# A change to a kernel

A Trainium2 kernel in raw Bass. Each change is traced through the code before it is run; then its result is given, and at the end why.

## The inputs

From the reference program:

~~~python
kernel_name = 'mk_prb_d1_jaxref_r8_8e6943'
~~~

The reference program's inputs, by name, type and shape:

~~~text
L0_attn_x: float32 [2, 1024, 128]
L0_attn_wq: float32 [1024, 128]
L0_attn_w_kv_down: float32 [64, 128]
L0_attn_w_k_up: float32 [1024, 64]
L0_attn_w_v_up: float32 [1024, 64]
L0_attn_wo: float32 [128, 1024]
L0_ffn_gate_weight: float32 [16, 128]
L0_ffn_expert_up: float32 [16, 128, 64]
L0_ffn_expert_down: float32 [16, 64, 128]
L0_ffn_shared_up: float32 [128, 256]
L0_ffn_shared_down: float32 [256, 128]
~~~

## The kernel

This version passes the check below. Parts that the changes do not touch are left out, as marked.

~~~python
from contextlib import ExitStack
import numpy as np
import concourse.bass as bass
from concourse import mybir
f32 = mybir.dt.float32
f32r = mybir.dt.float32r
bf16 = mybir.dt.bfloat16
ALU = mybir.AluOpType
ACT = mybir.ActivationFunctionType
AX = mybir.AxisListType
P = 128
B, S, D = 2, 1024, 128
HEADS, HD, LAT = 16, 64, 64
TILES = B * S // P
QB = S // P
QUADS = HEADS // 4
UNITS = B * QUADS
HALF = HD // 2
E, EI, SI = 16, 64, 256
CH = (E * EI + SI) // P
ECH = E * EI // P
GROUPS, TOPG, TOPK = 4, 2, 4
SCALING = 2.5
EPS = 1e-5
TB = 512
LONG, SHORT = [7, 6, 5, 4], [0, 1, 2, 3]
RING = 8
LAG = 3
SLOTS = LAG + 1
PAIRS = 2
GRPS = 4 * PAIRS * UNITS
FAST = 7
SLOW = QB + 1 - FAST
def unit_of(k):
    return k // 8
def pair_of(k):
    return k % 8 // 4
def blocks_of(k, r):
    return (LONG if r < 2 else SHORT)[k % 4] + 1
def ring_col(k, r):
    return k % RING * 4 + r
QW = S // 4
PIECES = 8
EARLY = [6, 5]
LATER = sum(EARLY)
def early_pieces(w, k):
    return [sum(EARLY[:w]) + k] if k < EARLY[w] else []
def pieces_at(k):
    return [k + LATER] if 0 <= k < PIECES * UNITS - LATER else []
def quarter(e):
    return slice(e % 4 * QW, e % 4 * QW + QW)
def rope_bank(e):
    return 6 + e % 2 if e < LATER else 7
PAD = E // 2
BLOCKS = B * S // TB
PASSES, PASS_CH, DOWN_LAG = B * S // (2 * TB), 2 * ECH, 2
STACK = 16 * 4
SWAPS = 4 * 16
RING4 = 4
def block_kernel(nc, x, wq, w_down, w_kup, w_vup, wo, gate, e_up, e_down, s_up, s_down,
                 c_rope, c_ident, c_mask, c_sel, c_lower, out):
    ctx = ExitStack()
    with ctx:
        def sb(name, shape, dt, into=ctx):
            return into.enter_context(nc.sbuf_tensor(name, shape, dt))
        def sem(name):
            return ctx.enter_context(nc.semaphore(name))
        acc = sb("acc", [P, TILES, P], f32)
        rope = sb("rope", [P, 2, S], f32)
        xT = sb("xT", [P, B * S], f32)
        lT = sb("lT", [P, B * S], f32r)
        wqT = sb("wqT", [P, 2 * QUADS, P], f32)
        wkT = sb("wkT", [P, 2 * QUADS, 2, P], f32r)
        lat = sb("lat", [P, TILES, LAT], f32)
        latp = sb("latp", [P, TILES, LAT], f32)
        mix = sb("mix", [P, HEADS // 2, P], f32)
        ident = sb("ident", [P, P], f32)
        identb = sb("identb", [P, P], bf16)
        mask = sb("mask", [P, S], bf16)
        prod = sb("prod", [P, 2, 2, 2, QW], f32)
# ... lines 81 to 85 left out
        first = ExitStack()
# ... lines 87 to 90 left out
        roped = [roped0, sb("roped1", [P, 2, 2, S], f32)]
        early = ExitStack()
        with early:
            hid_shared = sb("hid_shared", [P, 2, CH - ECH, TB], f32, early)
            shared_out = sb("shared_out", [P, TILES, P], f32, early)
            top8 = sb("top8", [P, TILES, 8], f32, early)
            prefix = sb("prefix", [P, 2, TILES, PAD + E], f32, early)
            wk_raw = sb("wk_raw", [P, 2 * QUADS, 2, LAT], f32, early)
            wv_raw = sb("wv_raw", [P, HEADS // 2, LAT], f32, early)
            woT = sb("woT", [P, HEADS // 2, P], f32, early)
            comb3 = sb("comb3", [P, TILES, P], bf16, early)
            sel_raw = sb("sel_raw", [P, ECH * P], f32, early)
            lower = sb("lower", [P, E, E], f32, early)
            mask_raw = sb("mask_raw", [P, P], f32, early)
            gate_raw = sb("gate_raw", [E, D], f32, early)
            tokenT = sb("tokenT", [P, LAT + E], f32, early)
            wd_raw = sb("wd_raw", [P, D], f32, early)
            wdT = sb("wdT", [P, P], f32, early)
            stats = sb("stats", [P, TILES, 6], f32, early)
            mv = sb("mv", [P, TILES, 2], f32, early)
            std = sb("std", [P, 4, TILES], f32, early)
            route = sb("route", [P, 8, TILES * E], f32, early)
            hid = sb("hid", [P, ECH, TB], f32, early)
            up = sb("up", [P, CH * P], f32, early)
            down = sb("down", [P, CH, P], f32, early)
            sel = sb("sel", [P, ECH, P], bf16, early)
            cT = sb("cT", [P, B * S], bf16, early)
        prob = [[sb(f"prob{s}{a}", [P, (QB + 1) * P], f32) for a in range(2)] for s in range(2)]
        zig = [sb(f"zig{s}", [P, 4, 2, FAST, 32], f32) for s in range(RING4)]
        fastT = [sb(f"fastT{s}", [P, 4, 2, FAST, 32], f32) for s in range(RING4)]
        slowT = [sb(f"slowT{s}", [P, 2, SLOW, P], f32) for s in range(SLOTS)]
        oT = [sb(f"oT{s}", [P, 2 * P], f32) for s in range(2)]
        scaled = [sb(f"scaled{s}", [P, 2, 2, P], f32) for s in range(2)]
        ps = ctx.enter_context(nc.psum_tensor("ps", [P, 8, TB], f32))
        def long_ps(a):
            return ps[:, 2 * a:2 * a + 2, :].rearrange("p a n -> p (a n)")
        def row_ps(k, r):
            width = blocks_of(k, r) * P
            return long_ps(r)[:, 0:width] if r < 2 else ps[:, r - 2, 0:width]
        def row_sb(k, r):
            lo = 0 if r < 2 else blocks_of(k, 0) * P
            return prob[k % 2][r % 2][:, lo:lo + blocks_of(k, r) * P]
        def packed_blocks(k):
            return [(r, kb) for r in (0, 2) for kb in range(blocks_of(k, r))]
        def halves(bank, t):
            return ps[:, bank, :].rearrange("p (g h t j) -> p t g h j", g=2, h=4, t=2)[:, t]
        def quad_rows(weights, t):
            return weights.rearrange("p (g t) (h j) -> p t g h j", t=2, h=4)[:, t]
        in_ident, in_consts, in_small, in_wq, in_wk, in_wv, in_rope, in_exp = map(
            sem, "in_ident in_consts in_small in_wq in_wk in_wv in_rope in_exp".split())
        in_x = [sem("in_x0"), sem("in_x1")]
        zeroed, ln_var, ln_std, ln_done, dve_own = map(sem, "zeroed ln_var ln_std ln_done dve_own".split())
        wk_twice, consts_cast, first_pe, first_act, first_dve = map(
            sem, "wk_twice consts_cast first_pe first_act first_dve".split())
        comb_done, combT_pe, combT_done = map(sem, "comb_done combT_pe combT_done".split())
        up_pe, silu_act, gated, down_pe, added, shared_up, shared_act, shared_down, shared_out_done = map(
            sem, "up_pe silu_act gated down_pe added shared_up shared_act shared_down shared_out_done".split())
        long_done, short_done, max_done, exp_done, rden_done = map(
            sem, "long_done short_done max_done exp_done rden_done".split())
        slow_pe, slow_act, zig_done, pv_done, o_done, proj_pe, scaled_done, ad_done = map(
            sem, "slow_pe slow_act zig_done pv_done o_done proj_pe scaled_done ad_done".split())
        rope_pe, rope_dve, rot_done, stored = map(sem, "rope_pe rope_dve rot_done stored".split())
        in_fast = [sem(f"in_fast{s}") for s in range(RING4)]
        in_latp = sem("in_latp")
        in_first = [sem("in_first0"), sem("in_first1")]
        in_qk = [sem("in_qk0"), sem("in_qk1")]
        block = ctx.enter_context(nc.Block())
        @block.sync
        def _(sp):
            x_tiles = x.rearrange("b (i p) d -> p (b i) d", p=P)
            for half in range(2):
                tiles = slice(QB * half, QB * half + QB)
                sp.dma_start(acc[:, tiles, :], x_tiles[:, tiles, :]).then_inc(in_x[half], 16)
            sp.dma_start(wk_raw[:, :, 0, :], w_kup.rearrange("(c p) l -> p c l", p=P)).then_inc(in_wk, 16)
            sp.dma_start(lower[:], c_lower).then_inc(in_consts, 16)
            sp.dma_start(mask_raw[:], c_mask).then_inc(in_consts, 16)
            sp.dma_start(sel_raw[:], c_sel).then_inc(in_consts, 16)
            sp.dma_start(down[:, 0:ECH, :], e_down.rearrange("(c f) i h -> (f i) c h", f=2)).then_inc(in_exp, 16)
            sp.dma_start(down[:, ECH:, :], s_down.rearrange("(c p) h -> p c h", p=P)).then_inc(in_exp, 16)
            sp.dma_start(up[:, E * EI:], s_up).then_inc(in_exp, 16)
            sp.dma_start(up[:, 0:E * EI].rearrange("p (e i) -> p e i", i=EI),
                         e_up.rearrange("e h i -> h e i")).then_inc(in_exp, 16)
            sp.dma_start(rope[:], c_rope).then_inc(in_rope, 16)
            def stack(n, p):
                for a in range(2):
                    for t in range(2):
                        head, at = 2 * p + a, HD * a + HALF * t
                        sp.dma_start(qk[p][at:at + HALF, :, :],
                                     roped[n % 2][HALF * head:HALF * head + HALF, :, t, :]).then_inc(in_first[p], 16)
            def exchange(k):
                s = k % RING4
                sp.wait_ge(zig_done, 2 * k + 2)
                if k >= RING4:
                    sp.wait_ge(pv_done, k - RING4 + 1)
                for qi in range(4):
                    sp.dma_start(fastT[s][:, qi], zig[s][32 * qi:32 * qi + 32]).then_inc(in_fast[s], 16)
            sp.wait_ge(first_act, 11)
            for c in range(4):
                sp.dma_start(latp[bass.ds(c, 32, step=4)], lat[32 * c:32 * c + 32]).then_inc(in_latp, 16)
            sp.wait_ge(rot_done, PIECES)
            for p in range(PAIRS):
                stack(0, p)
            out_tiles = out.rearrange("b (i p) d -> p (b i) d", p=P)
            def stack_half(n, p, q):
                for a in range(2):
                    for t in range(2):
                        head, at = 2 * p + a, HD * a + HALF * t
                        sp.dma_start(qk[p][at:at + HALF, q, :],
                                     roped[n % 2][HALF * head:HALF * head + HALF, q, t, :]).then_inc(in_qk[p], 16)
            for k in range(GRPS):
                exchange(k)
                n = unit_of(k + 6)
                if (k + 6) % 8 == 0 and 1 <= n < UNITS:
                    sp.wait_ge(short_done, 2 * (8 * n - 4))
                    sp.wait_ge(rot_done, PIECES * n + 4)
                    stack_half(n, 0, 0)
                n = unit_of(k + 4)
                if (k + 4) % 8 == 0 and 1 <= n < UNITS:
                    sp.wait_ge(rot_done, PIECES * (n + 1))
                    stack_half(n, 0, 1)
                n = unit_of(k + 2)
                if (k + 2) % 8 == 0 and 1 <= n < UNITS:
                    sp.wait_ge(short_done, 2 * 8 * n)
                    stack_half(n, 1, 0)
                if k % 8 == 0 and 1 <= unit_of(k) < UNITS:
# ... lines 216 to 228 left out
        def _(pe):
            def done(ins):
                ins.then_inc(first_pe, 1)
# ... lines 232 to 274 left out
                done(last)
            def rotary(e):
                n, z = e // PIECES, e % PIECES
                tokens = bass.ds(n // QUADS * S + z % 4 * QW, QW)
                for t in range(2):
                    to = ps[:, rope_bank(e), t * QW:(t + 1) * QW]
                    w = 2 * (n % QUADS) + t
                    if z < 4:
                        last = nc.tensor.matmul(to, wqT[:, w, :], xT[:, tokens], start=True, stop=True)
                    else:
                        nc.tensor.matmul(to, wkT[:, w, 0, :], lT[:, tokens], start=True, stop=False)
                        last = nc.tensor.matmul(to, wkT[:, w, 1, :], lT[:, tokens], start=False, stop=True)
                last.then_inc(rope_pe, 1)
            pe.wait_ge(in_exp, 64)
            for b in range(BLOCKS + 1):
# ... lines 290 to 319 left out
            pe.wait_ge(combT_done, 1)
            pe.wait_ge(shared_out_done, BLOCKS)
            def scores(k, r, chunk):
                p, width = pair_of(k), blocks_of(k, r) * P
                rows = slice(width - P, width)
                lo, hi = chunk * TB, min(chunk * TB + TB, width)
                ended = hi == width
                for a in range(2):
                    half = slice(HD * a, HD * a + HD)
                    to = long_ps(a)[:, lo:hi] if r == 0 else ps[:, a, lo:hi]
                    mm = nc.tensor.matmul(to, qk[p][half, 0, rows], qk[p][half, 1, lo:hi], start=True, stop=True)
                    if ended:
                        mm.then_inc(long_done if r == 0 else short_done, 1)
            def long_scores(k):
                if k:
                    pe.wait_ge(max_done, 4 * k)
                if k % 4 == 0:
                    n, p = unit_of(k), pair_of(k)
                    if n:
                        pe.wait_ge(in_qk[p], 2 * STACK * n)
                    else:
                        pe.wait_ge(in_first[p], STACK)
                for chunk in range(2):
                    scores(k, 0, chunk)
            def short_scores(k):
                pe.wait_ge(max_done, 4 * k + 1)
                scores(k, 2, 0)
            def turn_slow(k):
                pe.wait_ge(exp_done, 4 * k + 4)
                if k:
                    pe.wait_ge(slow_act, k)
                else:
                    pe.wait_ge(added, 2 * BLOCKS)
                for a in range(2):
                    for n in range(SLOW):
                        at = FAST + n
                        last = nc.tensor.transpose(ps[:, 4, (SLOW * a + n) * P:(SLOW * a + n + 1) * P],
                                                   prob[k % 2][a][:, at * P:(at + 1) * P], ident[:])
                last.then_inc(slow_pe, 1)
            def products(k):
                s, first = k % RING4, QB * (unit_of(k) // QUADS)
                pe.wait_ge(slow_act, k + 1)
                pe.wait_ge(in_fast[s], SWAPS * (k // RING4 + 1))
                if k == 0:
                    pe.wait_ge(in_latp, 64)
                if k:
                    pe.wait_ge(o_done, k)
                for at, (r, kb) in enumerate(packed_blocks(k)):
                    for a in range(2):
                        to = ps[HD * a:HD * a + HD, 6, (r // 2) * P:(r // 2 + 1) * P]
                        if at < FAST:
                            values, probs = latp, fastT[s][:, :, a, at, :]
                        else:
                            values, probs = lat, slowT[k % SLOTS][:, a, at - FAST, :]
                        last = nc.tensor.matmul(to, values[:, first + kb, :], probs, start=(at == 0),
                                                stop=(at == QB))
                last.then_inc(pv_done, 1)
            def project(k):
                m0 = unit_of(k) % QUADS * 2 + pair_of(k)
                pe.wait_ge(o_done, k + 1)
                pe.wait_ge(rope_dve, min(k + LAG + 1 + LATER, PIECES * UNITS))
                if k:
                    pe.wait_ge(scaled_done, 4 * k)
                for c in range(2):
                    for a in range(2):
                        half = slice(HD * a, HD * a + HD)
                        last = nc.tensor.matmul(ps[:, 7 - 2 * a, c * P:(c + 1) * P],
                                                oT[k % 2][half, c * P:(c + 1) * P], mix[half, m0, :],
                                                start=True, stop=True)
                        if c == 1:
                            last.then_inc(proj_pe, 1)
            for w in range(PASSES):
                for k in range(PASS_CH + DOWN_LAG):
# ... lines 393 to 406 left out
                    for e in early_pieces(w, k):
                        if e >= 2:
                            pe.wait_ge(rope_dve, e - 1)
                        rotary(e)
                    d = k - DOWN_LAG
                    if d >= 0:
                        c = d % ECH
                        pe.wait_ge(gated, w * PASS_CH + d + 1)
                        if d == 0:
                            pe.wait_ge(added, w * 2 + BLOCKS)
                        for i in range(TB // P):
                            last = nc.tensor.matmul(ps[:, 4 + d // ECH, i * P:(i + 1) * P],
                                                    hid[:, c, i * P:(i + 1) * P], down[:, c, :],
                                                    start=(c == 0 and i == 0), stop=(c == ECH - 1 and i == TB // P - 1))
                        last.then_inc(down_pe, 1)
            for k in range(-1, GRPS + LAG + 1):
                if 0 <= k and k + 1 < GRPS:
                    long_scores(k + 1)
                if k >= LAG + 1:
                    project(k - LAG - 1)
                if 0 <= k < GRPS:
                    turn_slow(k)
                if k + 1 < GRPS:
                    short_scores(k + 1)
                for e in pieces_at(k):
                    if k >= LAG + 1:
                        pe.wait_ge(scaled_done, 4 * (k - LAG - 1) + 2)
                    pe.wait_ge(rope_dve, e)
                    rotary(e)
                if LAG <= k < GRPS + LAG:
                    products(k - LAG)
        @block.scalar
        def _(act):
            def copy(dst, src, scale=1.0):
                return nc.scalar.activation(dst, src, ACT.Copy, scale=scale)
            def copied(ins):
                ins.then_inc(first_act, 1)
            def bank4(bank):
                return ps[:, bank, :].rearrange("p (c n) -> p c n", c=4)
            act.dma_start(ident[:], c_ident).then_inc(in_ident, 16)
            for half in range(2):
                act.dma_start(wd_raw[LAT * half:LAT * half + LAT, :], w_down).then_inc(in_small, 16)
            act.dma_start(gate_raw[:], gate).then_inc(in_small, 16)
            act.dma_start(wq_raw[:], wq.rearrange("(c p) d -> p c d", p=P)).then_inc(in_wq, 16)
            act.dma_start(wo_raw[:].rearrange("p c r -> p (c r)"), wo).then_inc(in_wv, 16)
            act.dma_start(wv_raw[:], w_vup.rearrange("(c p) l -> p c l", p=P)).then_inc(in_wv, 16)
            act.wait_ge(ln_var, 1)
            nc.scalar.activation(std[:, 1, :], std[:, 0, :], ACT.Sqrt).then_inc(ln_std, 1)
            act.wait_ge(first_pe, 1)
            copy(wdT[:], ps[:, 0, 0:P])
            copy(tokenT[:, 0:LAT], ps[:, 0, 0:LAT])
            copied(copy(tokenT[:, LAT:], ps[:, 0, P:P + E]))
            for half in range(2):
                act.wait_ge(first_pe, 2 + half)
                for t in range(2):
                    last = copy(quad_rows(wqT[:, 4 * half:4 * half + 4, :], t), halves(1 + half, t), HD ** -0.5)
# ... lines 463 to 485 left out
            for b in range(BLOCKS + 1):
# ... lines 487 to 498 left out
                if b:
                    act.wait_ge(shared_down, b)
                    copy(shared_out[:, 4 * b - 4:4 * b, :], bank4(3 + (b - 1) % 2)).then_inc(shared_out_done, 1)
            for w in range(PASSES):
                for k in range(PASS_CH):
                    act.wait_ge(up_pe, w * PASS_CH + k + 1)
                    if w * PASS_CH + k >= ECH:
                        act.wait_ge(down_pe, w * PASS_CH + k - ECH + 1)
                    nc.scalar.activation(hid[:, k % ECH, :], ps[:, k % 2, :], ACT.Silu).then_inc(silu_act, 1)
            def copy_output(k):
                act.wait_ge(pv_done, k + 1)
                if k >= 2:
                    act.wait_ge(proj_pe, 2 * (k - 1))
                copy(oT[k % 2][:], ps[:, 6, 0:2 * P]).then_inc(o_done, 1)
            def scale_rows(k):
                act.wait_ge(rden_done, k + 1)
                if k >= 2:
                    act.wait_ge(ad_done, 2 * (k - 1))
                for a in range(2):
                    act.wait_ge(proj_pe, 2 * k + a + 1)
                    for c in range(2):
                        col = ring_col(k, 2 * c + a)
                        copy(scaled[k % 2][:, a, 1 - c, :], ps[:, 7 - 2 * a, c * P:(c + 1) * P],
                             rden[:, col:col + 1]).then_inc(scaled_done, 1)
            def softmax_exp(k, r):
                col = ring_col(k, r)
                act.wait_ge(max_done, 4 * k + r + 1)
                row = row_sb(k, r)
                nc.scalar.activation(row, row, ACT.Exp, bias=negmax[:, col:col + 1], scale=-1.0,
                                     accum_out=den[:, col:col + 1]).then_inc(exp_done, 1)
            def copy_slow(k):
                act.wait_ge(slow_pe, k + 1)
                if k >= SLOTS:
                    act.wait_ge(pv_done, k - SLOTS + 1)
                copy(slowT[k % SLOTS][:], ps[:, 4, :].rearrange("p (a c n) -> p a c n", a=2, c=SLOW)).then_inc(slow_act, 1)
            for k in range(-1, GRPS + LAG + 1):
                if k >= LAG + 1:
                    scale_rows(k - LAG - 1)
                if k + 1 < GRPS:
                    softmax_exp(k + 1, 0)
                    softmax_exp(k + 1, 1)
                if 0 <= k < GRPS:
                    copy_slow(k)
                if LAG <= k < GRPS + LAG:
                    copy_output(k - LAG)
                if k + 1 < GRPS:
                    softmax_exp(k + 1, 2)
                    softmax_exp(k + 1, 3)
        @block.vector
        def _(dve):
            own = [0]
            def then(ins):
                own[0] += 1
                ins.then_inc(dve_own, 1)
                dve.wait_ge(dve_own, own[0])
            for i in range(TILES):
                if i % QB == 0:
                    dve.wait_ge(in_x[i // QB], 16)
                last = nc.vector.bn_stats(stats[:, i, :], acc[:, i, :])
            then(last)
            for i in range(TILES):
                last = nc.vector.bn_aggr(mv[:, i, :], stats[:, i, :])
            then(last)
            nc.vector.tensor_scalar(std[:, 0, :], mv[:, :, 1], EPS, None, ALU.add).then_inc(ln_var, 1)
            dve.wait_ge(ln_std, 1)
            then(nc.vector.reciprocal(std[:, 2, :], std[:, 1, :]))
            then(nc.vector.tensor_tensor(std[:, 3, :], std[:, 0, :], std[:, 2, :], ALU.mult))
# ... lines 566 to 568 left out
            for i in range(TILES):
                nc.vector.tensor_scalar(xn[:, i, :], acc[:, i, :], mv[:, i, 0:1], std[:, 0, i:i + 1],
                                        ALU.subtract, ALU.mult).then_inc(ln_done, 1)
            for half in range(2):
                dve.wait_ge(first_act, 4 + half)
                for t in range(2):
                    hi = quad_rows(wkT[:, 4 * half:4 * half + 4, 0, :].bitcast(f32), t)
# ... lines 576 to 578 left out
            def turn(e):
                if e >= 2:
                    dve.wait_ge(rot_done, e - 1)
                dve.wait_ge(rope_pe, e + 1)
                halves_ = ps[:, rope_bank(e), :].rearrange("p (t n) -> p t n", t=2)
                nc.vector.tensor_tensor(prod[:, e % 2], halves_.unsqueeze(2).broadcast_to([P, 2, 2, QW]),
                                        rope[:, :, quarter(e)].unsqueeze(1).broadcast_to([P, 2, 2, QW]),
                                        ALU.mult).then_inc(rope_dve, 1)
            dve.wait_ge(first_act, 10)
            G = TILES * GROUPS
            r_ = [route[:, n, :] for n in range(8)]
            then(nc.vector.tensor_scalar(r_[1], r_[0], 1.0, None, ALU.add))
            then(nc.vector.reciprocal(r_[2], r_[1]))
            four = r_[2].rearrange("p (g a b) -> p g a b", a=2, b=2)
# ... lines 593 to 604 left out
            def ranks(vals, n, over, ties, low_n, result):
                v = vals.rearrange("p (t e) -> p t e", e=n)
                other = v.unsqueeze(2).broadcast_to([P, TILES, n, n])
                this = v.unsqueeze(3).broadcast_to([P, TILES, n, n])
                nc.vector.tensor_tensor(over, other, this, ALU.is_gt)
                then(nc.vector.tensor_tensor(ties, other, this, ALU.is_equal))
                then(nc.vector.tensor_tensor(ties, ties, low_n.unsqueeze(1).broadcast_to([P, TILES, n, n]), ALU.mult))
                then(nc.vector.tensor_tensor(over, over, ties, ALU.add))
                then(nc.vector.tensor_reduce(result.rearrange("p (t e) -> p t e", e=n), over, AX.X, ALU.add))
# ... lines 614 to 651 left out
            for part in range(3):
                to = comb3[:, :, 32 * part:32 * part + E]
                left = rest.rearrange("p (t e) -> p t e", e=E)
                if part == 2:
                    nc.vector.tensor_copy(to, left).then_inc(comb_done, 1)
                else:
                    then(nc.vector.tensor_copy(to, left))
# ... lines 659 to 661 left out
            def add_down(w, block_):
                dve.wait_ge(added, BLOCKS)
                dve.wait_ge(down_pe, w * PASS_CH + (block_ + 1) * ECH)
                rows = acc[:, bass.ds(w * (2 * TB // P) + block_ * (TB // P), TB // P), :]
                nc.vector.tensor_tensor(rows, rows, ps[:, 4 + block_, :].rearrange("p (c n) -> p c n", c=4),
                                        ALU.add).then_inc(added, 1)
            for c, bank in enumerate((7, 0, 1, 2)):
                dve.wait_ge(first_act, 12 + c)
                rows, cols = slice(LAT, 2 * LAT), slice(c * TB, (c + 1) * TB)
                nc.vector.tensor_tensor(lT[rows, cols], ps[rows, bank, :], lT[rows, cols].bitcast(f32),
                                        ALU.subtract).then_inc(first_dve, 1)
            dve.wait_ge(in_rope, 16)
            def row_max(k, r):
                col, width = ring_col(k, r), blocks_of(k, r) * P
                if r < 2:
                    dve.wait_ge(long_done, 2 * k + r + 1)
                else:
                    dve.wait_ge(short_done, 2 * k + r - 1)
                if k >= 2:
                    dve.wait_ge(slow_pe, k - 1)
                    dve.wait_ge(zig_done, 2 * (k - 2) + r % 2 + 1)
                nc.vector.tensor_tensor_reduce(row_sb(k, r), row_ps(k, r), mask[:, S - width:], -1.0, 3e38,
                                               ALU.add, ALU.min,
                                               accum_out=negmax[:, col:col + 1]).then_inc(max_done, 1)
            def reciprocals(k):
                cols = slice(ring_col(k, 0), ring_col(k, 0) + 4)
                dve.wait_ge(exp_done, 4 * k + 4)
                nc.vector.reciprocal(rden[:, cols], den[:, cols]).then_inc(rden_done, 1)
            def turn_fast(k, a):
                dve.wait_ge(exp_done, 4 * k + a + 3)
                if k >= RING4:
                    dve.wait_ge(in_fast[k % RING4], SWAPS * (k // RING4))
                nc.vector.transpose(zig[k % RING4][:, :, a].rearrange("p c b n -> p b c n"),
                                    prob[k % 2][a][:, 0:FAST * P].rearrange("p (b c n) -> p b c n", b=FAST, c=4))\
                    .then_inc(zig_done, 1)
            for w in range(PASSES):
                for k in range(PASS_CH):
                    dve.wait_ge(silu_act, w * PASS_CH + k + 1)
                    nc.vector.tensor_tensor(hid[:, k % ECH, :], hid[:, k % ECH, :], ps[:, 2 + k % 2, :],
                                            ALU.mult).then_inc(gated, 1)
                    for e in early_pieces(w, k):
                        turn(e)
# ... lines 704 to 707 left out
                    row_max(0, 1)
                add_down(w, 1)
            for k in range(-1, GRPS):
                if 0 <= k and k + 1 < GRPS:
                    row_max(k + 1, 0)
                    row_max(k + 1, 1)
                if k + 1 < GRPS:
                    row_max(k + 1, 2)
                    row_max(k + 1, 3)
                for e in pieces_at(k):
                    turn(e)
                if k >= 0:
                    turn_fast(k, 0)
                    turn_fast(k, 1)
                    reciprocals(k)
        @block.gpsimd
        def _(pool):
            pool.wait_ge(in_wk, 16)
            nc.gpsimd.tensor_copy(wk_raw[:, :, 1, :], wk_raw[:, :, 0, :]).then_inc(wk_twice, 1)
            nc.gpsimd.memset(comb3[:], 0.0)
            nc.gpsimd.memset(prefix[:, :, :, 0:PAD], 0.0).then_inc(zeroed, 1)
            pool.wait_ge(in_ident, 16)
            nc.gpsimd.tensor_copy(identb[:], ident[:]).then_inc(consts_cast, 1)
            pool.wait_ge(in_consts, 16 * 3)
            nc.gpsimd.memset(mask[:, 0:S - P], 0.0)
            nc.gpsimd.tensor_copy(mask[:, S - P:], mask_raw[:]).then_inc(consts_cast, 1)
            nc.gpsimd.tensor_copy(sel[:].rearrange("p c n -> p (c n)"), sel_raw[:]).then_inc(consts_cast, 1)
            for b in range(BLOCKS):
                pool.wait_ge(shared_out_done, b + 1)
                rows = acc[:, 4 * b:4 * b + 4, :]
                nc.gpsimd.tensor_tensor(rows, rows, shared_out[:, 4 * b:4 * b + 4, :], ALU.add).then_inc(added, 1)
            def rotate(e):
                n, z = e // PIECES, e % PIECES
                pool.wait_ge(rope_dve, e + 1)
                if n >= 2 and z == 0:
                    for p in range(PAIRS):
                        if n == 2:
                            pool.wait_ge(in_first[p], STACK)
                        else:
                            pool.wait_ge(in_qk[p], 2 * STACK * (n - 2))
                x1, x2 = prod[:, e % 2, 0], prod[:, e % 2, 1]
                to = roped[n % 2][:, z // 4, :, quarter(e)]
                nc.gpsimd.tensor_tensor(to[:, 0, :], x1[:, 0, :], x2[:, 1, :], ALU.subtract)
                nc.gpsimd.tensor_tensor(to[:, 1, :], x2[:, 0, :], x1[:, 1, :], ALU.add).then_inc(rot_done, 1)
            def add_head(k, a):
                lower_i, gap = SHORT[k % 4], LONG[k % 4] - SHORT[k % 4]
                rows = acc[:, bass.ds(unit_of(k) // QUADS * QB + lower_i, 2, step=gap), :]
                if 2 * k + a:
                    pool.wait_ge(ad_done, 2 * k + a)
                pool.wait_ge(scaled_done, 4 * k + 2 * a + 2)
                nc.gpsimd.tensor_tensor(rows, rows, scaled[k % 2][:, a], ALU.add).then_inc(ad_done, 1)
            for e in range(LATER):
                rotate(e)
            pool.wait_ge(added, 2 * BLOCKS)
            for k in range(-1, GRPS + LAG + 1):
                if k >= LAG + 1:
# ... lines 764 to 767 left out
def kernel(L0_attn_x, L0_attn_wq, L0_attn_w_kv_down, L0_attn_w_k_up, L0_attn_w_v_up, L0_attn_wo,
           L0_ffn_gate_weight, L0_ffn_expert_up, L0_ffn_expert_down, L0_ffn_shared_up, L0_ffn_shared_down):
    import concourse.bacc as bacc
    from concourse.bass_utils import run_bass_kernel_spmd
    inv_freq = (np.float32(1.0) / np.float32(10000.0) ** (np.arange(0, HD, 2, dtype=np.float32) / np.float32(HD)))
    angle = (np.arange(S, dtype=np.float32)[None, :] * inv_freq[:, None]).astype(np.float32)
    rope = np.stack([np.cos(angle), np.sin(angle)], 1).astype(np.float32)
    rope = np.ascontiguousarray(np.tile(rope, (4, 1, 1)))
    sel = np.zeros((P, ECH, P), np.float32)
    for part in range(3):
        for e in range(E):
            sel[32 * part + e, e // 2, EI * (e % 2):EI * (e % 2) + EI] = 1.0
    lower = np.ascontiguousarray(np.broadcast_to(np.tril(np.ones((E, E), np.float32), -1), (P, E, E)))
    arrays = {
# ... lines 782 to 790 left out
    for name in list(arrays):
        a = np.ascontiguousarray(arrays[name])
        arrays[name] = a
        args.append(nc.dram_tensor(name, a.shape, mybir.dt.from_np(a.dtype), kind="ExternalInput").ap())
    args.append(nc.dram_tensor("out", (B, S, D), f32, kind="ExternalOutput").ap())
# ... lines 796 to 799 left out
~~~

## The check

Each version is built for the chip and then run in the instruction-level simulator with its race detector on. The run must end, and the outputs must be finite and agree with the reference within bounds. A version can fail by a data race, a semaphore race, a deadlock, NaN or inf, wrong values, a read of memory that it has not written, or a refusal by the build. The simulator fills memory that was never written with NaN and refuses most reads of bytes that still belong to an earlier tile. The race detector takes semaphore waits and drains, with what follows from them, as order. Queue order serves between TensorE's matmuls and transposes, except in the row-tile case below; on another engine it does not order a compute instruction's write after an earlier compute instruction's read, whatever the distance. It also counts as data races, when nothing orders them, two engines on one PSUM bank and 32-partition quadrant, reads included; two matmuls from different row tiles of one tiling mode into one bank and quadrant; and two Pool instructions in which different Q7 cores both read or both write the same 16 partitions, the cores being counted from each operand's start partition. A wait on an engine's compute instruction covers its earlier compute instructions. Most reads of SBUF or PSUM bytes last written under another tensor's name are refused, padding included.

## Change 1, to the kernel above

~~~diff
--- before.py
+++ after.py
@@ -26,11 +26,8 @@
 LONG, SHORT = [7, 6, 5, 4], [0, 1, 2, 3]
 RING = 8
 LAG = 3
-SLOTS = LAG + 1
 PAIRS = 2
 GRPS = 4 * PAIRS * UNITS
-FAST = 7
-SLOW = QB + 1 - FAST
 def unit_of(k):
     return k // 8
 def pair_of(k):
@@ -50,13 +47,14 @@
 def quarter(e):
     return slice(e % 4 * QW, e % 4 * QW + QW)
 def rope_bank(e):
-    return 6 + e % 2 if e < LATER else 7
+    return 6 + e % 2 if e < LATER else 4
 PAD = E // 2
 BLOCKS = B * S // TB
 PASSES, PASS_CH, DOWN_LAG = B * S // (2 * TB), 2 * ECH, 2
 STACK = 16 * 4
 SWAPS = 4 * 16
 RING4 = 4
+ZIGS = 3
 def block_kernel(nc, x, wq, w_down, w_kup, w_vup, wo, gate, e_up, e_down, s_up, s_down,
                  c_rope, c_ident, c_mask, c_sel, c_lower, out):
     ctx = ExitStack()
@@ -66,12 +64,11 @@
         def sem(name):
             return ctx.enter_context(nc.semaphore(name))
         acc = sb("acc", [P, TILES, P], f32)
-        rope = sb("rope", [P, 2, S], f32)
+        rope = sb("rope", [P, 3, S], f32)
         xT = sb("xT", [P, B * S], f32)
         lT = sb("lT", [P, B * S], f32r)
         wqT = sb("wqT", [P, 2 * QUADS, P], f32)
         wkT = sb("wkT", [P, 2 * QUADS, 2, P], f32r)
-        lat = sb("lat", [P, TILES, LAT], f32)
         latp = sb("latp", [P, TILES, LAT], f32)
         mix = sb("mix", [P, HEADS // 2, P], f32)
         ident = sb("ident", [P, P], f32)
@@ -99,7 +96,7 @@
             wv_raw = sb("wv_raw", [P, HEADS // 2, LAT], f32, early)
             woT = sb("woT", [P, HEADS // 2, P], f32, early)
             comb3 = sb("comb3", [P, TILES, P], bf16, early)
-            sel_raw = sb("sel_raw", [P, ECH * P], f32, early)
+            lat = sb("lat", [P, TILES, LAT], f32, early)
             lower = sb("lower", [P, E, E], f32, early)
             mask_raw = sb("mask_raw", [P, P], f32, early)
             gate_raw = sb("gate_raw", [E, D], f32, early)
@@ -114,11 +111,14 @@
             up = sb("up", [P, CH * P], f32, early)
             down = sb("down", [P, CH, P], f32, early)
             sel = sb("sel", [P, ECH, P], bf16, early)
+            once = ExitStack()
+            with once:
+                sel_raw = sb("sel_raw", [P, ECH * P], f32, once)
             cT = sb("cT", [P, B * S], bf16, early)
         prob = [[sb(f"prob{s}{a}", [P, (QB + 1) * P], f32) for a in range(2)] for s in range(2)]
-        zig = [sb(f"zig{s}", [P, 4, 2, FAST, 32], f32) for s in range(RING4)]
-        fastT = [sb(f"fastT{s}", [P, 4, 2, FAST, 32], f32) for s in range(RING4)]
-        slowT = [sb(f"slowT{s}", [P, 2, SLOW, P], f32) for s in range(SLOTS)]
+        zig = [sb(f"zig{s}", [P, 4, 2, QB + 1, 32], f32) for s in range(ZIGS)]
+        fastT = [sb(f"fastT{s}", [P, 4, 2, QB + 1, 32], f32) for s in range(RING4)]
+        raw = sb("raw", [P, 2, 2, QW], f32)
         oT = [sb(f"oT{s}", [P, 2 * P], f32) for s in range(2)]
         scaled = [sb(f"scaled{s}", [P, 2, 2, P], f32) for s in range(2)]
         ps = ctx.enter_context(nc.psum_tensor("ps", [P, 8, TB], f32))
@@ -132,6 +132,9 @@
             return prob[k % 2][r % 2][:, lo:lo + blocks_of(k, r) * P]
         def packed_blocks(k):
             return [(r, kb) for r in (0, 2) for kb in range(blocks_of(k, r))]
+        def turns(e):
+            two = rope[:, 0:2, quarter(e)]
+            return bass.AP(two.tensor, two.offset, [two.ap[0], [S, 2], two.ap[1], two.ap[2]])
         def halves(bank, t):
             return ps[:, bank, :].rearrange("p (g h t j) -> p t g h j", g=2, h=4, t=2)[:, t]
         def quad_rows(weights, t):
@@ -147,9 +150,10 @@
             sem, "up_pe silu_act gated down_pe added shared_up shared_act shared_down shared_out_done".split())
         long_done, short_done, max_done, exp_done, rden_done = map(
             sem, "long_done short_done max_done exp_done rden_done".split())
-        slow_pe, slow_act, zig_done, pv_done, o_done, proj_pe, scaled_done, ad_done = map(
-            sem, "slow_pe slow_act zig_done pv_done o_done proj_pe scaled_done ad_done".split())
-        rope_pe, rope_dve, rot_done, stored = map(sem, "rope_pe rope_dve rot_done stored".split())
+        zig_done, pv_done, o_done, proj_pe, scaled_done, ad_done = map(
+            sem, "zig_done pv_done o_done proj_pe scaled_done ad_done".split())
+        rope_pe, rope_dve, rope_act, rope_pool, rot_done, stored = map(
+            sem, "rope_pe rope_dve rope_act rope_pool rot_done stored".split())
         in_fast = [sem(f"in_fast{s}") for s in range(RING4)]
         in_latp = sem("in_latp")
         in_first = [sem("in_first0"), sem("in_first1")]
@@ -183,7 +187,7 @@
                 if k >= RING4:
                     sp.wait_ge(pv_done, k - RING4 + 1)
                 for qi in range(4):
-                    sp.dma_start(fastT[s][:, qi], zig[s][32 * qi:32 * qi + 32]).then_inc(in_fast[s], 16)
+                    sp.dma_start(fastT[s][:, qi], zig[k % ZIGS][32 * qi:32 * qi + 32]).then_inc(in_fast[s], 16)
             sp.wait_ge(first_act, 11)
             for c in range(4):
                 sp.dma_start(latp[bass.ds(c, 32, step=4)], lat[32 * c:32 * c + 32]).then_inc(in_latp, 16)
@@ -278,7 +282,7 @@
                 tokens = bass.ds(n // QUADS * S + z % 4 * QW, QW)
                 for t in range(2):
                     to = ps[:, rope_bank(e), t * QW:(t + 1) * QW]
-                    w = 2 * (n % QUADS) + t
+                    w = 2 * (n % QUADS) + 1 - t
                     if z < 4:
                         last = nc.tensor.matmul(to, wqT[:, w, :], xT[:, tokens], start=True, stop=True)
                     else:
@@ -344,40 +348,23 @@
             def short_scores(k):
                 pe.wait_ge(max_done, 4 * k + 1)
                 scores(k, 2, 0)
-            def turn_slow(k):
-                pe.wait_ge(exp_done, 4 * k + 4)
-                if k:
-                    pe.wait_ge(slow_act, k)
-                else:
-                    pe.wait_ge(added, 2 * BLOCKS)
-                for a in range(2):
-                    for n in range(SLOW):
-                        at = FAST + n
-                        last = nc.tensor.transpose(ps[:, 4, (SLOW * a + n) * P:(SLOW * a + n + 1) * P],
-                                                   prob[k % 2][a][:, at * P:(at + 1) * P], ident[:])
-                last.then_inc(slow_pe, 1)
             def products(k):
                 s, first = k % RING4, QB * (unit_of(k) // QUADS)
-                pe.wait_ge(slow_act, k + 1)
                 pe.wait_ge(in_fast[s], SWAPS * (k // RING4 + 1))
                 if k == 0:
                     pe.wait_ge(in_latp, 64)
+                    pe.wait_ge(rope_dve, LATER)
                 if k:
                     pe.wait_ge(o_done, k)
                 for at, (r, kb) in enumerate(packed_blocks(k)):
                     for a in range(2):
                         to = ps[HD * a:HD * a + HD, 6, (r // 2) * P:(r // 2 + 1) * P]
-                        if at < FAST:
-                            values, probs = latp, fastT[s][:, :, a, at, :]
-                        else:
-                            values, probs = lat, slowT[k % SLOTS][:, a, at - FAST, :]
-                        last = nc.tensor.matmul(to, values[:, first + kb, :], probs, start=(at == 0),
-                                                stop=(at == QB))
+                        last = nc.tensor.matmul(to, latp[:, first + kb, :], fastT[s][:, :, a, at, :],
+                                                start=(at == 0), stop=(at == QB))
                 last.then_inc(pv_done, 1)
             def project(k):
                 m0 = unit_of(k) % QUADS * 2 + pair_of(k)
                 pe.wait_ge(o_done, k + 1)
-                pe.wait_ge(rope_dve, min(k + LAG + 1 + LATER, PIECES * UNITS))
                 if k:
                     pe.wait_ge(scaled_done, 4 * k)
                 for c in range(2):
@@ -424,15 +411,14 @@
                     long_scores(k + 1)
                 if k >= LAG + 1:
                     project(k - LAG - 1)
-                if 0 <= k < GRPS:
-                    turn_slow(k)
+                for e in pieces_at(k):
+                    if e > LATER:
+                        pe.wait_ge(rope_act, e - LATER)
+                    else:
+                        pe.wait_ge(added, 2 * BLOCKS)
+                    rotary(e)
                 if k + 1 < GRPS:
                     short_scores(k + 1)
-                for e in pieces_at(k):
-                    if k >= LAG + 1:
-                        pe.wait_ge(scaled_done, 4 * (k - LAG - 1) + 2)
-                    pe.wait_ge(rope_dve, e)
-                    rotary(e)
                 if LAG <= k < GRPS + LAG:
                     products(k - LAG)
         @block.scalar
@@ -526,19 +512,20 @@
                 row = row_sb(k, r)
                 nc.scalar.activation(row, row, ACT.Exp, bias=negmax[:, col:col + 1], scale=-1.0,
                                      accum_out=den[:, col:col + 1]).then_inc(exp_done, 1)
-            def copy_slow(k):
-                act.wait_ge(slow_pe, k + 1)
-                if k >= SLOTS:
-                    act.wait_ge(pv_done, k - SLOTS + 1)
-                copy(slowT[k % SLOTS][:], ps[:, 4, :].rearrange("p (a c n) -> p a c n", a=2, c=SLOW)).then_inc(slow_act, 1)
+            def copy_rope(e):
+                act.wait_ge(rope_pe, e + 1)
+                if e >= LATER + 2:
+                    act.wait_ge(rope_pool, e - LATER - 1)
+                copy(raw[:, e % 2], ps[:, rope_bank(e), :].rearrange("p (t n) -> p t n", t=2)).then_inc(rope_act, 1)
             for k in range(-1, GRPS + LAG + 1):
                 if k >= LAG + 1:
                     scale_rows(k - LAG - 1)
                 if k + 1 < GRPS:
                     softmax_exp(k + 1, 0)
+                for e in pieces_at(k):
+                    copy_rope(e)
+                if k + 1 < GRPS:
                     softmax_exp(k + 1, 1)
-                if 0 <= k < GRPS:
-                    copy_slow(k)
                 if LAG <= k < GRPS + LAG:
                     copy_output(k - LAG)
                 if k + 1 < GRPS:
@@ -582,8 +569,7 @@
                 dve.wait_ge(rope_pe, e + 1)
                 halves_ = ps[:, rope_bank(e), :].rearrange("p (t n) -> p t n", t=2)
                 nc.vector.tensor_tensor(prod[:, e % 2], halves_.unsqueeze(2).broadcast_to([P, 2, 2, QW]),
-                                        rope[:, :, quarter(e)].unsqueeze(1).broadcast_to([P, 2, 2, QW]),
-                                        ALU.mult).then_inc(rope_dve, 1)
+                                        turns(e), ALU.mult).then_inc(rope_dve, 1)
             dve.wait_ge(first_act, 10)
             G = TILES * GROUPS
             r_ = [route[:, n, :] for n in range(8)]
@@ -678,7 +664,6 @@
                 else:
                     dve.wait_ge(short_done, 2 * k + r - 1)
                 if k >= 2:
-                    dve.wait_ge(slow_pe, k - 1)
                     dve.wait_ge(zig_done, 2 * (k - 2) + r % 2 + 1)
                 nc.vector.tensor_tensor_reduce(row_sb(k, r), row_ps(k, r), mask[:, S - width:], -1.0, 3e38,
                                                ALU.add, ALU.min,
@@ -689,10 +674,10 @@
                 nc.vector.reciprocal(rden[:, cols], den[:, cols]).then_inc(rden_done, 1)
             def turn_fast(k, a):
                 dve.wait_ge(exp_done, 4 * k + a + 3)
-                if k >= RING4:
-                    dve.wait_ge(in_fast[k % RING4], SWAPS * (k // RING4))
-                nc.vector.transpose(zig[k % RING4][:, :, a].rearrange("p c b n -> p b c n"),
-                                    prob[k % 2][a][:, 0:FAST * P].rearrange("p (b c n) -> p b c n", b=FAST, c=4))\
+                if k >= ZIGS:
+                    dve.wait_ge(in_fast[(k - ZIGS) % RING4], SWAPS * ((k - ZIGS) // RING4 + 1))
+                nc.vector.transpose(zig[k % ZIGS][:, :, a].rearrange("p c b n -> p b c n"),
+                                    prob[k % 2][a][:].rearrange("p (b c n) -> p b c n", b=QB + 1, c=4))\
                     .then_inc(zig_done, 1)
             for w in range(PASSES):
                 for k in range(PASS_CH):
@@ -711,13 +696,12 @@
                 if 0 <= k and k + 1 < GRPS:
                     row_max(k + 1, 0)
                     row_max(k + 1, 1)
+                if k >= 0:
+                    turn_fast(k, 0)
                 if k + 1 < GRPS:
                     row_max(k + 1, 2)
                     row_max(k + 1, 3)
-                for e in pieces_at(k):
-                    turn(e)
                 if k >= 0:
-                    turn_fast(k, 0)
                     turn_fast(k, 1)
                     reciprocals(k)
         @block.gpsimd
@@ -738,17 +722,22 @@
                 nc.gpsimd.tensor_tensor(rows, rows, shared_out[:, 4 * b:4 * b + 4, :], ALU.add).then_inc(added, 1)
             def rotate(e):
                 n, z = e // PIECES, e % PIECES
-                pool.wait_ge(rope_dve, e + 1)
+                if e < LATER:
+                    pool.wait_ge(rope_dve, e + 1)
+                else:
+                    pool.wait_ge(rope_act, e - LATER + 1)
+                    pool.wait_ge(rot_done, e - 1)
+                    nc.gpsimd.tensor_tensor(prod[:, e % 2], raw[:, e % 2].unsqueeze(2).broadcast_to([P, 2, 2, QW]),
+                                            turns(e), ALU.mult).then_inc(rope_pool, 1)
+                    pool.wait_ge(rope_pool, e - LATER + 1)
                 if n >= 2 and z == 0:
                     for p in range(PAIRS):
                         if n == 2:
                             pool.wait_ge(in_first[p], STACK)
                         else:
                             pool.wait_ge(in_qk[p], 2 * STACK * (n - 2))
-                x1, x2 = prod[:, e % 2, 0], prod[:, e % 2, 1]
-                to = roped[n % 2][:, z // 4, :, quarter(e)]
-                nc.gpsimd.tensor_tensor(to[:, 0, :], x1[:, 0, :], x2[:, 1, :], ALU.subtract)
-                nc.gpsimd.tensor_tensor(to[:, 1, :], x2[:, 0, :], x1[:, 1, :], ALU.add).then_inc(rot_done, 1)
+                nc.gpsimd.tensor_tensor(roped[n % 2][:, z // 4, :, quarter(e)], prod[:, e % 2, 0], prod[:, e % 2, 1],
+                                        ALU.add).then_inc(rot_done, 1)
             def add_head(k, a):
                 lower_i, gap = SHORT[k % 4], LONG[k % 4] - SHORT[k % 4]
                 rows = acc[:, bass.ds(unit_of(k) // QUADS * QB + lower_i, 2, step=gap), :]
@@ -771,7 +760,7 @@
     from concourse.bass_utils import run_bass_kernel_spmd
     inv_freq = (np.float32(1.0) / np.float32(10000.0) ** (np.arange(0, HD, 2, dtype=np.float32) / np.float32(HD)))
     angle = (np.arange(S, dtype=np.float32)[None, :] * inv_freq[:, None]).astype(np.float32)
-    rope = np.stack([np.cos(angle), np.sin(angle)], 1).astype(np.float32)
+    rope = np.stack([-np.sin(angle), np.cos(angle), np.sin(angle)], 1).astype(np.float32)
     rope = np.ascontiguousarray(np.tile(rope, (4, 1, 1)))
     sel = np.zeros((P, ECH, P), np.float32)
     for part in range(3):
~~~

### Trace

1. The diff, in order.
   - SLOTS, FAST and SLOW go. `rope_bank` for e >= 11 moves from 7 to 4, and ZIGS = 3 is new.
   - `rope` grows to three planes. `lat` moves into `early`, at the place of `sel_raw`. `sel_raw` moves to `once`, under `cT`.
   - `zig` is 3 and `fastT` 4 tiles of nine blocks. `slowT` goes and `raw` is new.
   - `turns(e)` is a hand-built pattern. Semaphores `slow_*` go; `rope_act` and `rope_pool` come.
   - `exchange` reads `zig[k % ZIGS]`. `rotary` swaps halves.
   - PE drops `turn_slow`, `products` uses only `latp`, and rotary moves ahead of `short_scores`.
   - ACT gains `copy_rope`. DVE drops late `turn` and reorders `turn_fast`. Pool multiplies and adds. The host table becomes -sin, cos, sin.

2. Rotary arithmetic. `w = 2 * (n % QUADS) + 1 - t` makes half 0 x2 and half 1 x1. `turns` has steps [S,2],[S,2],[1,256], so entry (t,i) reads plane t+i. The products are t=0: -x2·sin, x2·cos; t=1: x1·cos, x1·sin. The sum over t is x1·cos - x2·sin and x2·cos + x1·sin, the same as the old subtract and add. The highest plane is 2 of 3, and all steps stay in the row. The values are right.

3. `rope` on Pool: who orders its load? Pool's `rotate(0)` waits `rope_dve` 1, and DVE waited `in_rope` 16 before `turn`. Closed.

4. Prod and raw slots. `rotate(11)` writes `prod[1]` after `rot_done` 10, so rotate 9's read is done; its DVE writer is covered by `rope_dve`. The add waits `rope_pool` 1. `copy_rope(11)` fills `raw[1]`, 12 fills `raw[0]`, and 13 waits `rope_pool` 1, the multiply of piece 11. The last, e = 63, waits `rope_pool` 51, the multiply of 61. Pool operands are all SBUF, from partition 0.

5. PSUM. Bank 4 held the down sums; `rotary(11)` waits `added` 8 (4 Pool + 4 DVE). `rotary(12)` waits `rope_act` 1, so ACT has read the bank. `products(0)` waits `rope_dve` 11 before bank 6, and that also frees bank 7 for `project(0)`. Project uses 7 and 5, scores 0 to 3. No collision appears.

6. Deadlock. At k=0 PE runs `long_scores(1)`, `rotary(11)`, `short_scores(1)`; ACT runs exp(1,0), `copy_rope(11)`, exp(1,1). DVE's `row_max(1,0)` and `(1,1)` need only the long scores. `turn_fast(0,0)` needs `exp_done` 3, from ACT's k=-1 trip. In a middle trip, k=8n-4, SP waits `rot_done` 8n+8; piece k+11 = 8n+7 is rotated in Pool's trip k, which needs head k-4 and ACT's `copy_rope` of that piece. `turn_fast(k)` waits exchange k-3, which waits `pv_done` k-6. In the last loop trips there are no pieces, and project(31) comes at k=35 in its UNITS=8 analogue (GRPS=64, so project(63) at k=67). No cycle in the printed lines.

7. `turn_fast` slot reuse: k=3 waits `in_fast[0]` 64, exchange 0's four DMAs; k=4 waits `in_fast[1]` 64; k=63 waits `in_fast[0]` 64·16, exchange 60. Exchange 64 does not exist, and exchange k+1 on the same semaphore follows `zig_done` of k+1. Closed. `prob` reuse waits `zig_done`, and transposes were its other reader until removed, so dropping `slow_pe` is sound.

8. Space. `rope` +4096 and `lat` -4096 cancel. The late overlay is 4·4608 + 3·9216 + 4·9216 + 4096 + 2048 + 4096 = 93184 against 90112 before, +3072. Printed `early` totals 83520. The declarations at lines 81 to 90 are left out. With plausible sizes for them the total is near 211072 of about 212,800, so it seems to fit, but it cannot be formed exactly.

9. `sel_raw` under `cT`: bytes 79424 to 83520. Pool reads `sel_raw` in its third `consts_cast`. The `cT` writer and what PE waits for before the comb transposes are left out (partly left out: kernel), so this stays open.

10. `raw` at 82944 to 87040 covers `cT`'s tail. ACT's copy waits `rope_pe` 12, a PE instruction after every `cT` read. `fastT` lies over route, hid, up, down, sel and cT; its DMA follows `zig_done`, and DVE passed `down_pe` 32 in `add_down(1, 1)`. Closed.

11. `lat` now lies in reused bytes. The tiles before it take 8192+8192+512+3072+4096+2048+4096+4096 = 34304, so `lat` is 34304 to 38400. Late tiles: prob to 18432, `zig0` to 27648, `zig1` 27648 to 36864, `zig2` to 46080. So `zig1` and `zig2` overwrite `lat`. Writes of `turn_fast(1, 0)` include c=3, a=0, at zig1 offset 6912 to 8064, that is 34560 to 35712, inside `lat`.

12. Who still reads `lat`? PE `products` no longer does, but SP's four `dma_start(latp[...], lat[...]).then_inc(in_latp, 16)` do. Who waits for them before `turn_fast(1, 0)`? `in_latp` is awaited in printed code only by PE in `products(0)`, at PE trip k=3. DVE's write at trip k=1 waits `exp_done` 7. That chain runs through ACT exp(1,2), `max_done` and scores(1), back to `in_first` and to issue after `first_act`. None of it includes `products(0)`. The first DVE wait on `in_fast` is at k=3.

13. Could the `in_first` completions cover the latp DMAs, issued earlier on SP? The Trainium skill's page on DMA bandwidth and descriptors says completion is not FIFO per issuing engine and nothing orders DMAs across the 16 engines; only the DMA's own full semaphore count shows it done. Within one engine's queue an earlier descriptor has finished reading, but that does not reach across engines. The check counts semaphore waits. Before the change `lat` was permanent and needed no such wait. A read of `lat` by the DMA and a write by DVE through `zig1` are therefore left without order.

14. Weighing. The firm finding is step 12: `lat` bytes read by DMA and overwritten by `turn_fast(1, 0)` with no wait on `in_latp` between them. It holds on every schedule for a detector that goes by waits, although in time the DMA is long done. An unseen `in_latp` wait, or queue order credited to DMAs, would lift it. The `sel_raw`/`cT` overlay and the tight space are lesser risks. The forecast is a data race.

Verdict before the run: it fails with a data race (chance of passing: 39 in 100).

### Result

The version passed the check. It also gave the right result on a Trainium2 chip.

## Why change 1 passed

A near version was refused by the build:

~~~text
AssertionError: ran out of SBUF while allocating tensor cT (dt.bfloat16[128, 2048]); need 4096B, have 3232B (base=226112, top=229344)
  line 781, in kernel: block_kernel(nc, *args)
  line 116, in block_kernel: cT = sb("cT", [P, B * S], bf16, early)
  line 63, in sb: return into.enter_context(nc.sbuf_tensor(name, shape, dt))
~~~

From that version to this one (the hunks that bear on the fault; 2 others are left out):

~~~diff
--- before.py
+++ after.py
@@ -65,11 +65,9 @@
             return ctx.enter_context(nc.semaphore(name))
         acc = sb("acc", [P, TILES, P], f32)
-        rope = sb("rope", [P, 2, 2, S], f32)
-        raw = sb("raw", [P, 2, 2, QW], f32)
+        rope = sb("rope", [P, 3, S], f32)
         xT = sb("xT", [P, B * S], f32)
         lT = sb("lT", [P, B * S], f32r)
         wqT = sb("wqT", [P, 2 * QUADS, P], f32)
         wkT = sb("wkT", [P, 2 * QUADS, 2, P], f32r)
-        lat = sb("lat", [P, TILES, LAT], f32)
         latp = sb("latp", [P, TILES, LAT], f32)
         mix = sb("mix", [P, HEADS // 2, P], f32)
@@ -99,5 +97,5 @@
             woT = sb("woT", [P, HEADS // 2, P], f32, early)
             comb3 = sb("comb3", [P, TILES, P], bf16, early)
-            sel_raw = sb("sel_raw", [P, ECH * P], f32, early)
+            lat = sb("lat", [P, TILES, LAT], f32, early)
             lower = sb("lower", [P, E, E], f32, early)
             mask_raw = sb("mask_raw", [P, P], f32, early)
@@ -114,8 +112,12 @@
             down = sb("down", [P, CH, P], f32, early)
             sel = sb("sel", [P, ECH, P], bf16, early)
+            once = ExitStack()
+            with once:
+                sel_raw = sb("sel_raw", [P, ECH * P], f32, once)
             cT = sb("cT", [P, B * S], bf16, early)
         prob = [[sb(f"prob{s}{a}", [P, (QB + 1) * P], f32) for a in range(2)] for s in range(2)]
         zig = [sb(f"zig{s}", [P, 4, 2, QB + 1, 32], f32) for s in range(ZIGS)]
         fastT = [sb(f"fastT{s}", [P, 4, 2, QB + 1, 32], f32) for s in range(RING4)]
+        raw = sb("raw", [P, 2, 2, QW], f32)
         oT = [sb(f"oT{s}", [P, 2 * P], f32) for s in range(2)]
         scaled = [sb(f"scaled{s}", [P, 2, 2, P], f32) for s in range(2)]
@@ -131,4 +133,7 @@
         def packed_blocks(k):
             return [(r, kb) for r in (0, 2) for kb in range(blocks_of(k, r))]
+        def turns(e):
+            two = rope[:, 0:2, quarter(e)]
+            return bass.AP(two.tensor, two.offset, [two.ap[0], [S, 2], two.ap[1], two.ap[2]])
         def halves(bank, t):
             return ps[:, bank, :].rearrange("p (g h t j) -> p t g h j", g=2, h=4, t=2)[:, t]
@@ -756,7 +761,6 @@
     inv_freq = (np.float32(1.0) / np.float32(10000.0) ** (np.arange(0, HD, 2, dtype=np.float32) / np.float32(HD)))
     angle = (np.arange(S, dtype=np.float32)[None, :] * inv_freq[:, None]).astype(np.float32)
-    cos, sin = np.cos(angle), np.sin(angle)
-    rope = np.stack([np.stack([-sin, cos], 1), np.stack([cos, sin], 1)], 1).astype(np.float32)
-    rope = np.ascontiguousarray(np.tile(rope, (4, 1, 1, 1)))
+    rope = np.stack([-np.sin(angle), np.cos(angle), np.sin(angle)], 1).astype(np.float32)
+    rope = np.ascontiguousarray(np.tile(rope, (4, 1, 1)))
     sel = np.zeros((P, ECH, P), np.float32)
     for part in range(3):
~~~

The version holds on space and on reused bytes. The message puts the near version's `cT` at base 226112, with 3232 bytes left and 4096 needed, so it is 864 short.

Three permanent tiles shrink or leave: `rope` drops from 16384 to 12288 bytes, and `raw` and `lat` leave with 4096 each. `cT` then starts near 213824. The tiles printed before `cT` in `early` total 79424, so `early` starts near 134400. The late tiles total 93184 and end near 227584, 1760 below the top of 229344. With four `rope` planes they would end near 231680 (not run). `turns` saves the plane: steps `[S, 2]` and `two.ap[1]` reach planes 0,1 and 1,2 of -sin, cos, sin.

The riskiest access is `zig1` over `lat`, which the `latp` DMAs read. PE's `in_first` wait precedes every score, hence `turn_fast(1, 0)`. The DMA page of the Trainium skill makes each increment a strongly ordered write, behind every earlier write of its SDMA engine. The `latp` and `stack` DMAs each span 32 partitions, so each uses all 16 engines. The full `in_first` count therefore likely covers the earlier `latp` copies. The pass does not show whether the checker credits this or an unprinted wait.

The trace in hindsight. Step 13 went wrong. It said the finished read "does not reach across engines" and took only a DMA's own semaphore as proof. The page's warning concerns a later DMA on fewer engines. The shapes `lat[32 * c:32 * c + 32]` and `qk[p][at:at + HALF, :, :]` both give 16 engines, and `sp.wait_ge(first_act, 11)` with four `latp` copies stands before `stack(0, p)`. A full `in_first` count then follows the `latp` writes on every engine, and PE waits for it before the first score. Step 14 turned the gap into a race "on every schedule" although step 12 had already traced the chain to `in_first`.

Step 6's "project(31) ... UNITS=8 analogue" is muddled: `GRPS` is 64, and the last is `project(63)` at k=67. Step 8's late total of 93184 is right. Step 9 rightly left the `sel_raw` and `cT` order open.

To carry over. When a tile that a DMA reads moves into reused bytes, check whether the full semaphore count of a later DMA on the same queue covers it: compare issuing engine, issue order and the number of SDMA engines each uses, and do not look only for a wait on the first DMA's own semaphore. Add up both overlay phases from the permanent base.
